# A change to a kernel

A Trainium2 kernel in raw Bass. Each change is traced through the code before it is run; then its result is given, and at the end why.

## The inputs

From the reference program:

~~~python
kernel_name = 'mk_dlrm_tower_d1_rec_r8_c9d72b'
~~~

The reference program's inputs, by name, type and shape:

~~~text
dense_ctx: float32 [1024, 16]
ids: int32 [1024, 39]
tbl_0: float32 [1000, 16]
tbl_1: float32 [1000, 16]
tbl_2: float32 [1250, 16]
tbl_3: float32 [125000, 16]
tbl_4: float32 [12500, 16]
tbl_5: float32 [1000, 16]
tbl_6: float32 [12500, 16]
tbl_7: float32 [1250, 16]
tbl_8: float32 [1000, 16]
tbl_9: float32 [1250, 16]
tbl_10: float32 [1250, 16]
tbl_11: float32 [1000, 16]
tbl_12: float32 [1000, 16]
tbl_13: float32 [125000, 16]
tbl_14: float32 [1000, 16]
tbl_15: float32 [1250, 16]
tbl_16: float32 [125000, 16]
tbl_17: float32 [1000, 16]
tbl_18: float32 [1250, 16]
tbl_19: float32 [125000, 16]
tbl_20: float32 [1000, 16]
tbl_21: float32 [12500, 16]
tbl_22: float32 [1000, 16]
tbl_23: float32 [1250, 16]
tbl_24: float32 [1250, 16]
tbl_25: float32 [12500, 16]
tbl_26: float32 [1250, 16]
tbl_27: float32 [125000, 16]
tbl_28: float32 [125000, 16]
tbl_29: float32 [125000, 16]
tbl_30: float32 [12500, 16]
tbl_31: float32 [1250, 16]
tbl_32: float32 [125000, 16]
tbl_33: float32 [125000, 16]
tbl_34: float32 [1000, 16]
tbl_35: float32 [1000, 16]
tbl_36: float32 [125000, 16]
tbl_37: float32 [1250, 16]
tbl_38: float32 [12500, 16]
W_top1: float32 [272, 512]
b_top1: float32 [512]
W_top2: float32 [512, 256]
b_top2: float32 [256]
W_top3: float32 [256, 1]
L0_rec_w0: float32 [1521, 128]
L0_rec_b0: float32 [128]
L0_rec_w1: float32 [4992, 128]
L0_rec_b1: float32 [128]
L0_rec_w2: float32 [4992, 128]
L0_rec_b2: float32 [128]
~~~

## The kernel

This version passes the check below.

~~~python
from contextlib import ExitStack
import numpy as np
import concourse.bass as bass
from concourse import mybir
ALU = mybir.AluOpType
ACT = mybir.ActivationFunctionType
F32 = mybir.dt.float32
F32R = mybir.dt.float32r
I32 = mybir.dt.int32
P = 128
F = 39
D = 16
S = 128
BATCH = 1024
POINTS = BATCH * D
BLOCK_SAMPLES = P // D
QBLOCKS = 4
QPOINTS = QBLOCKS * P
QUADS = POINTS // QPOINTS
QSAMPLES = QBLOCKS * BLOCK_SAMPLES
SEGQ = 8
SEGMENTS = QUADS // SEGQ
SEGB = SEGQ * QSAMPLES
DISTS = F // 2 + 1
DT = 3
TILES = -(-DISTS // DT)
ROWS = DT * F
LAST_ROWS = (DISTS - (TILES - 1) * DT) * F
GROUPS = 10
GW = 4 * S
FX = F + 1
RING = 5
PARTS = P // F
LROWS = PARTS * F
LOOKUPS = -(-QSAMPLES // PARTS)
H1, H2 = 512, 256
ACT_GROUPS = (0, 2, 4, 5, 7, 9)
DVE_GROUPS = {1: 0, 3: 2, 6: 5, 8: 7}
SLOT = {0: 0, 4: 1, 2: 2, 5: 3, 7: 4, 9: 5}
NA, ND, SLOTS = len(ACT_GROUPS), len(DVE_GROUPS), len(SLOT)
STORED = 16 * 2 * PARTS
CHAIN = 4
LOOKS = (range(0), range(0, 2), range(2, 8), range(8, LOOKUPS))
EARLY = 3
XD_AHEAD = QBLOCKS
def bass_dlrm_cin_tower(nc, t):
    with ExitStack() as ctx:
        def sb(name, shape, dt=F32):
            return ctx.enter_context(nc.sbuf_tensor(name, shape, dt))
        def psum(name, shape):
            return ctx.enter_context(nc.psum_tensor(name, shape, F32))
        def sem(name):
            return ctx.enter_context(nc.semaphore(name))
        ident = sb("ident", [P, P])
        mask = sb("mask", [P, BLOCK_SAMPLES])
        idx = sb("idx", [LROWS, QUADS * LOOKUPS], I32)
        idx_raw = sb("idx_raw", [LROWS, QUADS * LOOKUPS], I32)
        idx_now = sb("idx_now", [LROWS, LOOKUPS], I32)
        base = sb("base", [LROWS, 1])
        looked = sb("looked", [LROWS, LOOKUPS, D])
        fields = sb("fields", [ROWS, QPOINTS])
        pairs = sb("pairs", [P, TILES, QPOINTS])
        w0 = sb("w0", [ROWS, TILES, S])
        w0t = sb("w0t", [ROWS, TILES, S])
        w1h = sb("w1h", [P, F * S], F32R)
        w1l = sb("w1l", [P, F * S], F32R)
        w2 = sb("w2", [P, F, S])
        b0 = sb("b0", [P, 1])
        b2 = sb("b2", [P, 1])
        b2x = sb("b2x", [P, 1])
        x = sb("x", [P, QBLOCKS, FX])
        v32 = sb("v32", [P, QPOINTS])
        vh = sb("vh", [P, QPOINTS], F32R)
        vl = sb("vl", [P, QPOINTS], F32R)
        m = sb("m", [P, 2, SLOTS, GW])
        r = sb("r", [P, 2, SLOTS // 2, GW])
        y = sb("y", [P, 2, S])
        xd = sb("xd", [P, XD_AHEAD, FX, BLOCK_SAMPLES])
        g = sb("g", [P, FX, SEGB])
        z1 = sb("z1", [P, BATCH])
        z2 = sb("z2", [P, BATCH])
        bt1 = sb("bt1", [P, H1 // P])
        bt2 = sb("bt2", [P, H2 // P])
        wt3 = sb("wt3", [P, H2 // P])
        w1raw = g[:].rearrange("p i b -> p (i b)")[:, 0:F * S]
        idx_f = r[0:LROWS, 0, 0, 0:QUADS * LOOKUPS]
        wt1 = pairs[:, 0:2, :]
        wt2 = pairs[:, 2:4, :].rearrange("p a (c n) -> p (a c) n", n=H2)
        wt1d = pairs[0:D, 4, :]
        dense = pairs[0:D, 5:7, :]
        hidden = m[:].rearrange("p a c n -> p (a c) n")
        h1 = hidden[:, 0:8, :].rearrange("p (a f) n -> p a f n", a=2)
        h2 = hidden[:, 8:12, :].rearrange("p (a f) n -> p a f n", a=2)
        out_row = r[0:1, 0, 0:2, :]
        pt = psum("pt", [P, RING, GW])
        pv = psum("pv", [P, QPOINTS])
        pg = psum("pg", [P, GW])
        px = psum("px", [P, GW])
        pxt = px[:, 0:QBLOCKS * F].rearrange("p (c i) -> p c i", i=F)
        pz = px[:, SEGB:2 * SEGB]
        idx_in = sem("idx_in")
        consts_in = sem("consts_in")
        w0_in = sem("w0_in")
        w1_in = sem("w1_in")
        w2_in = sem("w2_in")
        mlp_in = sem("mlp_in")
        prep = sem("prep")
        idx_ready = sem("idx_ready")
        w0_ready = sem("w0_ready")
        w1h_ready = sem("w1h_ready")
        w1l_ready = sem("w1l_ready")
        b2_ready = sem("b2_ready")
        idx_staged = sem("idx_staged")
        looked_up = sem("looked_up")
        xt_stored = sem("xt_stored")
        fields_in = sem("fields_in")
        pairs_in = [sem(f"pairs_in{i}") for i in range(TILES)]
        pairs_ready = sem("pairs_ready")
        pairs_used = sem("pairs_used")
        xt_turned = sem("xt_turned")
        x_one = sem("x_one")
        x_ready = sem("x_ready")
        vh_ready = sem("vh_ready")
        v32_ready = sem("v32_ready")
        vl_ready = sem("vl_ready")
        t_ready = sem("t_ready")
        act_scaled = sem("act_scaled")
        dve_scaled = sem("dve_scaled")
        pool_added = sem("pool_added")
        chain = sem("chain")
        xd_ready = sem("xd_ready")
        g_made = sem("g_made")
        g_kept = sem("g_kept")
        l2_done = sem("l2_done")
        z_kept = sem("z_kept")
        z1_kept = sem("z1_kept")
        h_made = sem("h_made")
        h_kept = sem("h_kept")
        out_done = sem("out_done")
        xt_dram = t["xt"]
        block = ctx.enter_context(nc.Block())
        @block.sync
        def _(sp):
            sp.dma_start(idx_raw[:], t["ids"]).then_inc(idx_in, 16)
            sp.dma_start(base[:], t["base"]).then_inc(idx_in, 16)
            sp.dma_start(w0[:], t["w0"]).then_inc(w0_in, 16)
            sp.dma_start(w0t[:], t["w0t"]).then_inc(w0_in, 16)
            sp.dma_start(ident[:], t["ident"]).then_inc(consts_in, 16)
            sp.dma_start(mask[:], t["mask"]).then_inc(consts_in, 16)
            sp.dma_start(b0[:], t["b0"]).then_inc(consts_in, 16)
            sp.dma_start(b2[:], t["b2"]).then_inc(consts_in, 16)
            sp.dma_start(w1raw.rearrange("p (i s) -> p i s", s=S), t["w1"].rearrange("(i j) s -> j i s", j=S)).then_inc(w1_in, 16)
            for half in range(2):
                sp.dma_start(m[:, half, SLOT[GROUPS - 1], 3 * S:4 * S], t["b1"].partition_broadcast(P)).then_inc(consts_in, 16)
            def store(q):
                sp.wait_ge(looked_up, (q + 1) * (16 * LOOKUPS))
                for part in range(PARTS):
                    n = min(LOOKUPS, QSAMPLES - part * LOOKUPS)
                    src = looked[part * F:(part + 1) * F, 0:n, :].rearrange("f c d -> f (c d)")
                    for copy in range(2):
                        dst = xt_dram[copy * F:(copy + 1) * F, bass.ds(q * QPOINTS + part * (LOOKUPS * D), n * D)]
                        sp.dma_start(dst, src).then_inc(xt_stored, 16)
            def load(q):
                sp.wait_ge(xt_stored, (q + 1) * STORED)
                sp.wait_ge(pairs_ready, q * TILES + 1)
                sp.wait_ge(xt_turned, q + 1)
                cols = bass.ds(q * QPOINTS, QPOINTS)
                for rep in range(DT):
                    sp.dma_start(fields[rep * F:(rep + 1) * F, :], xt_dram[0:F, cols]).then_inc(fields_in, 16)
                for tile in range(TILES):
                    sp.wait_ge(pairs_used, q * TILES + tile + 1)
                    for kk in range(DT if tile < TILES - 1 else LAST_ROWS // F):
                        k = tile * DT + kk
                        sp.dma_start(pairs[kk * F:(kk + 1) * F, tile, :], xt_dram[k:k + F, cols]).then_inc(pairs_in[tile], 16)
            store(0)
            sp.dma_start(w2[:], t["w2"].rearrange("(i j) s -> j i s", j=S)).then_inc(w2_in, 16)
            sp.dma_start(bt1[:], t["bt1"]).then_inc(mlp_in, 16)
            sp.dma_start(bt2[:], t["bt2"]).then_inc(mlp_in, 16)
            sp.dma_start(wt3[:], t["wt3"]).then_inc(mlp_in, 16)
            with sp.Fori(0, QUADS - 1) as q:
                load(q)
                store(q + 1)
            load(QUADS - 1)
            sp.wait_ge(pairs_used, (QUADS + 1) * TILES)
            sp.dma_start(wt1, t["wt1"].rearrange("(c p) n -> p c n", p=P)).then_inc(mlp_in, 16)
            sp.dma_start(wt1d, t["wt1d"]).then_inc(mlp_in, 16)
            sp.dma_start(dense.rearrange("p a n -> p (a n)"), t["dense"]).then_inc(mlp_in, 16)
            sp.dma_start(wt2, t["wt2"].rearrange("(c p) n -> p c n", p=P)).then_inc(mlp_in, 16)
            sp.wait_ge(h_kept, 2 * (H1 + H2) // P + 2)
            sp.dma_start(t["out"], out_row.rearrange("p a n -> p (a n)")).then_inc(out_done, 16)
            sp.wait_ge(out_done, 16)
        @block.gpsimd
        def _(pool):
            pool.sem_inc(pool_added, 4)
            pool.wait_ge(idx_ready, 1)
            def stage(q, first=False):
                if not first:
                    pool.wait_ge(xt_stored, q * STORED)
                nc.gpsimd.tensor_copy(idx_now[:], idx[:, bass.ds(q * LOOKUPS, LOOKUPS)]).then_inc(idx_staged, 1)
            def lookups(which):
                for n in which:
                    nc.gpsimd.indirect_dma_start(
                        out=looked[:, n, :], out_offset=None, in_=t["tables"],
                        in_offset=bass.IndirectOffsetOnAxis(ap=idx_now[:, n:n + 1], axis=0),
                    ).then_inc(looked_up, 16)
            def diagonal(q, c):
                b = q * QBLOCKS + c
                pool.wait_ge(x_ready, q * 2 + (3 if c < 3 else 4))
                pool.wait_ge(g_made, b + 1)
                nc.gpsimd.tensor_tensor(
                    xd[:, c, :, :], x[:, c, :].unsqueeze(2).to_broadcast([P, FX, BLOCK_SAMPLES]),
                    mask[:].unsqueeze(1).to_broadcast([P, FX, BLOCK_SAMPLES]), ALU.mult).then_inc(xd_ready, 1)
            def add(q, c):
                par, b = c % 2, q * QBLOCKS + c
                pool.wait_ge(act_scaled, b * NA + NA + 4)
                pool.wait_ge(dve_scaled, b * ND + ND + 3)
                pool.wait_ge(chain, b * CHAIN + 2)
                nc.gpsimd.tensor_tensor(r[:, par, 0:2, :], m[:, par, 0:2, :], m[:, par, 2:4, :], ALU.add).then_inc(pool_added, 1)
                pool.wait_ge(pool_added, b * 2 + 5)
                nc.gpsimd.tensor_tensor(r[:, par, 0, :], r[:, par, 0, :], r[:, par, 1, :], ALU.add).then_inc(pool_added, 1)
            for q in range(3):
                stage(q, first=(q == 0))
                pool.wait_ge(idx_staged, q + 1)
                lookups(range(LOOKUPS))
            pool.wait_ge(consts_in, 96)
            pool.wait_ge(x_one, 1)
            def quad(q, look):
                for c in range(QBLOCKS):
                    diagonal(q, c)
                    if look and c == 1:
                        pool.wait_ge(idx_staged, q + 4)
                    add(q, c)
                    if look and c == 0:
                        stage(q + 3)
                    if look:
                        lookups(LOOKS[c])
            with pool.Fori(0, QUADS - 3) as q:
                quad(q, True)
            with pool.Fori(QUADS - 3, QUADS) as q:
                quad(q, False)
        @block.tensor
        def _(pe):
            pe.sem_inc(g_made, XD_AHEAD)
            pe.sem_inc(pairs_used, TILES)
            pe.sem_inc(xt_turned, 1)
            def layer0(q, between=None):
                pe.wait_ge(fields_in, (q + 1) * 16 * DT)
                pe.wait_ge(x_ready, q * 2 + 2)
                for c in range(QBLOCKS):
                    mm = pe.transpose(px[:, c * F:c * F + ROWS], fields[:, c * P:(c + 1) * P], ident[0:ROWS, 0:ROWS])
                mm.then_inc(xt_turned, 1)
                pe.wait_ge(v32_ready, q * 2 + 2)
                pe.wait_ge(vh_ready, q * 2 + 2)
                for tile in range(TILES):
                    if tile == 3 and between:
                        between()
                    rows = ROWS if tile < TILES - 1 else LAST_ROWS
                    pe.wait_ge(pairs_ready, q * TILES + tile + 2)
                    mm = pe.matmul(pv[:, :], w0[0:rows, tile, :], pairs[0:rows, tile, :],
                                   start=(tile == 0), stop=(tile == TILES - 1))
                    mm.then_inc(pairs_used, 1)
            def layer1(q, c, between=None):
                b = q * QBLOCKS + c
                pe.wait_ge(vh_ready, q * 2 + (3 if c < 3 else 4))
                pe.wait_ge(vl_ready, q * 2 + (1 if c < 3 else 2))
                pts = slice(c * P, (c + 1) * P)
                for n in range(GROUPS):
                    if n == RING and between:
                        between()
                    last = (n + RING) % GROUPS
                    before = b if n >= RING else b - 1
                    if last in ACT_GROUPS:
                        pe.wait_ge(act_scaled, before * NA + NA + ACT_GROUPS.index(last) + 1)
                    else:
                        pe.wait_ge(dve_scaled, before * ND + ND + list(DVE_GROUPS).index(last) + 1)
                    cols = slice(n * GW, min((n + 1) * GW, F * S))
                    w = cols.stop - cols.start
                    out = pt[:, n % RING, 0:w]
                    pe.matmul(out, vh[:, pts], w1h[:, cols], start=True, stop=False)
                    pe.matmul(out, vh[:, pts], w1l[:, cols], start=False, stop=False)
                    pe.matmul(out, vl[:, pts], w1h[:, cols], start=False, stop=True).then_inc(t_ready, 1)
            def gram(q, c):
                par, b = c % 2, q * QBLOCKS + c
                pe.wait_ge(chain, b * CHAIN + 3 * CHAIN)
                pe.wait_ge(xd_ready, b + 1)
                pe.wait_ge(g_kept, b + 1)
                pe.matmul(pg[:, 0:FX * BLOCK_SAMPLES], y[:, par, :],
                          xd[:, c, :, :].rearrange("p i b -> p (i b)"), start=True, stop=True).then_inc(g_made, 1)
            def layer2(seg):
                pe.wait_ge(w2_in, 16)
                pe.wait_ge(g_kept, (seg + 1) * (SEGQ * QBLOCKS) + 1)
                pe.wait_ge(z_kept, seg + 1)
                for i in range(F):
                    mm = pe.matmul(pz, w2[:, i, :], g[:, i, :], start=(i == 0), stop=(i == F - 1))
                mm.then_inc(l2_done, 1)
            def quad(q, more):
                layer1(q, 2, lambda: gram(q, 0))
                if more:
                    layer0(q + 1, lambda: gram(q, 1))
                    layer1(q, 3, lambda: gram(q, 2))
                    layer1(q + 1, 0)
                    layer1(q + 1, 1, lambda: gram(q, 3))
                else:
                    layer1(q, 3, lambda: gram(q, 1))
                    gram(q, 2)
                    gram(q, 3)
            pe.wait_ge(consts_in, 96)
            pe.wait_ge(w0_ready, 1)
            layer0(0)
            pe.wait_ge(w1h_ready, 1)
            pe.wait_ge(w1l_ready, 1)
            layer1(0, 0)
            layer1(0, 1)
            with pe.Fori(0, SEGMENTS - 1) as seg:
                with pe.Fori(0, SEGQ) as k:
                    quad(seg * SEGQ + k, True)
                layer2(seg)
            with pe.Fori(QUADS - SEGQ, QUADS - 1) as q:
                quad(q, True)
            quad(QUADS - 1, False)
            layer2(SEGMENTS - 1)
            pe.wait_ge(mlp_in, 7 * 16)
            pe.wait_ge(z_kept, SEGMENTS + 1)
            pe.wait_ge(z1_kept, SEGMENTS)
            for half in range(2):
                cols = slice(half * 512, (half + 1) * 512)
                for f in range(H1 // P):
                    out = pt[:, f, :]
                    fs = slice(f * P, (f + 1) * P)
                    if half:
                        pe.wait_ge(h_kept, f + 1)
                    pe.matmul(out, wt1[:, 0, fs], z1[:, cols], start=True, stop=False)
                    pe.matmul(out, wt1[:, 1, fs], z2[:, cols], start=False, stop=False)
                    pe.matmul(out, wt1d[:, fs], dense[:, half, :], start=False, stop=True).then_inc(h_made, 1)
            kept = 2 * H1 // P
            for half in range(2):
                for f in range(H2 // P):
                    pe.wait_ge(h_kept, kept)
                    out = pt[:, 2 * half + f, :]
                    for c in range(H1 // P):
                        mm = pe.matmul(out, wt2[:, c, f * P:(f + 1) * P], h1[:, half, c, :],
                                       start=(c == 0), stop=(c == H1 // P - 1))
                    mm.then_inc(h_made, 1)
            kept += 2 * H2 // P
            for half in range(2):
                pe.wait_ge(h_kept, kept)
                out = (pv if half else pg)[0:1, :]
                for c in range(H2 // P):
                    mm = pe.matmul(out, wt3[:, c:c + 1], h2[:, half, c, :], start=(c == 0), stop=(c == H2 // P - 1))
                mm.then_inc(h_made, 1)
        @block.scalar
        def _(act):
            act.sem_inc(act_scaled, NA)
            act.sem_inc(g_kept, 1)
            act.sem_inc(z_kept, 1)
            act.sem_inc(x_ready, 2)
            act.sem_inc(v32_ready, 2)
            act.sem_inc(vh_ready, 2)
            act.wait_ge(consts_in, 96)
            nc.scalar.activation(b2x[:], b2[:], ACT.Copy, scale=float(D)).then_inc(b2_ready, 1)
            act.wait_ge(w1_in, 16)
            nc.scalar.activation(w1h[:], w1raw, ACT.Copy).then_inc(w1h_ready, 1)
            def keep(q, part, first=False):
                blocks = slice(0, 3) if part == 0 else slice(3, 4)
                pts = slice(blocks.start * P, blocks.stop * P)
                before = q * QBLOCKS - (1 if part == 0 else 0)
                act.wait_ge(xt_turned, q + 2)
                if not first:
                    act.wait_ge(dve_scaled, before * ND + ND)
                    act.wait_ge(xd_ready, before)
                    act.wait_ge(act_scaled, before * NA + NA)
                nc.scalar.activation(x[:, blocks, 0:F], pxt[:, blocks, :], ACT.Copy).then_inc(x_ready, 1)
                act.wait_ge(pairs_used, (q + 2) * TILES)
                if not first:
                    act.wait_ge(t_ready, before * GROUPS)
                    act.wait_ge(vl_ready, q * 2)
                nc.scalar.activation(vh[:, pts], pv[:, pts], ACT.Identity, bias=b0[:, 0:1]).then_inc(vh_ready, 1)
                nc.scalar.activation(v32[:, pts], pv[:, pts], ACT.Identity, bias=b0[:, 0:1]).then_inc(v32_ready, 1)
            def scale(q, c):
                par, b = c % 2, q * QBLOCKS + c
                act.wait_ge(x_ready, q * 2 + (3 if c < 3 else 4))
                act.wait_ge(pool_added, b * 2 + 1)
                act.wait_ge(chain, b * CHAIN + 1)
                for n in ACT_GROUPS:
                    act.wait_ge(t_ready, b * GROUPS + n + 1)
                    fs = range(4 * n, min(4 * n + 4, F))
                    for i in fs:
                        s = slice((i % 4) * S, (i % 4 + 1) * S)
                        ins = nc.scalar.activation(m[:, par, SLOT[n], s], pt[:, n % RING, s], ACT.Copy, scale=x[:, c, i:i + 1])
                    ins.then_inc(act_scaled, 1)
            def keep_g(q, c, k):
                b = q * QBLOCKS + c
                act.wait_ge(g_made, b + XD_AHEAD + 1)
                nc.scalar.activation(g[:, :, bass.ds(k * QSAMPLES + c * BLOCK_SAMPLES, BLOCK_SAMPLES)],
                                     pg[:, 0:FX * BLOCK_SAMPLES].rearrange("p (i b) -> p i b", i=FX),
                                     ACT.Copy).then_inc(g_kept, 1)
            def quad(q, k, more):
                scale(q, 2)
                keep_g(q, 0, k)
                if more:
                    keep_g(q, 1, k)
                    keep(q + 1, 0)
                    scale(q, 3)
                    keep_g(q, 2, k)
                    keep(q + 1, 1)
                    scale(q + 1, 0)
                    scale(q + 1, 1)
                    keep_g(q, 3, k)
                else:
                    scale(q, 3)
                    keep_g(q, 1, k)
                    keep_g(q, 2, k)
                    keep_g(q, 3, k)
            def keep_z(seg):
                act.wait_ge(g_kept, (seg + 1) * (SEGQ * QBLOCKS) + 1)
                nc.scalar.activation(z1[:, bass.ds(seg * SEGB, SEGB)], g[:, F, :], ACT.Copy).then_inc(z1_kept, 1)
                act.wait_ge(l2_done, seg + 1)
                nc.scalar.activation(z2[:, bass.ds(seg * SEGB, SEGB)], pz, ACT.Identity, bias=b2x[:, 0:1]).then_inc(z_kept, 1)
            act.wait_ge(x_one, 1)
            keep(0, 0, first=True)
            keep(0, 1, first=True)
            act.wait_ge(b2_ready, 1)
            scale(0, 0)
            scale(0, 1)
            with act.Fori(0, SEGMENTS - 1) as seg:
                with act.Fori(0, SEGQ) as k:
                    quad(seg * SEGQ + k, k, True)
                keep_z(seg)
            with act.Fori(QUADS - SEGQ, QUADS - 1) as q:
                quad(q, q - (QUADS - SEGQ), True)
            quad(QUADS - 1, SEGQ - 1, False)
            keep_z(SEGMENTS - 1)
            act.wait_ge(mlp_in, 7 * 16)
            made = 0
            for layer, (hid, width, bias, bank) in enumerate(((h1, H1, bt1, 0), (h2, H2, bt2, 1))):
                for half in range(2):
                    for f in range(width // P):
                        made += 1
                        act.wait_ge(h_made, made)
                        src = pt[:, f if layer == 0 else 2 * half + f, :]
                        nc.scalar.activation(hid[:, half, f, :], src, ACT.Relu, bias=bias[:, f:f + 1]).then_inc(h_kept, 1)
            for half in range(2):
                act.wait_ge(h_made, made + 1 + half)
                nc.scalar.activation(out_row[:, half, :], (pv if half else pg)[0:1, :], ACT.Copy).then_inc(h_kept, 1)
        @block.vector
        def _(dve):
            dve.sem_inc(dve_scaled, ND)
            dve.sem_inc(chain, 2 * CHAIN)
            dve.sem_inc(pairs_ready, 1)
            nc.vector.memset(x[:, :, F:FX], 1.0).then_inc(x_one, 1)
            dve.wait_ge(idx_in, 32)
            nc.vector.tensor_copy(idx_f, idx_raw[:]).then_inc(prep, 1)
            dve.wait_ge(prep, 1)
            nc.vector.tensor_scalar(idx[:], idx_f, base[:, 0:1], None, ALU.add).then_inc(idx_ready, 1)
            dve.wait_ge(w0_in, 32)
            nc.vector.tensor_tensor(w0[:], w0[:], w0t[:], ALU.add).then_inc(w0_ready, 1)
            dve.wait_ge(w1h_ready, 1)
            nc.vector.tensor_tensor(w1l[:], w1raw, w1h[:].bitcast(F32), ALU.subtract).then_inc(w1l_ready, 1)
            def product(q, tile):
                n = DT if tile < TILES - 1 else LAST_ROWS // F
                dve.wait_ge(fields_in, (q + 1) * (16 * DT))
                dve.wait_ge(pairs_in[tile], (q + 1) * (16 * n))
                nc.vector.tensor_tensor(pairs[0:n * F, tile, :], pairs[0:n * F, tile, :], fields[0:n * F, :],
                                        ALU.mult).then_inc(pairs_ready, 1)
            def split(q, part):
                pts = slice(0, 3 * P) if part == 0 else slice(3 * P, 4 * P)
                dve.wait_ge(v32_ready, q * 2 + part + 3)
                nc.vector.tensor_tensor(vl[:, pts], v32[:, pts], vh[:, pts].bitcast(F32), ALU.subtract).then_inc(vl_ready, 1)
            def scale(q, c, j):
                par, b = c % 2, q * QBLOCKS + c
                n, onto = list(DVE_GROUPS.items())[j]
                if j == 0:
                    dve.wait_ge(x_ready, q * 2 + (3 if c < 3 else 4))
                dve.wait_ge(act_scaled, b * NA + NA + ACT_GROUPS.index(onto) + 1)
                dve.wait_ge(t_ready, b * GROUPS + n + 1)
                for i in range(4):
                    s = slice(i * S, (i + 1) * S)
                    ins = nc.vector.scalar_tensor_tensor(
                        out=m[:, par, SLOT[onto], s], in0=pt[:, n % RING, s], scalar=x[:, c, 4 * n + i:4 * n + i + 1],
                        in1=m[:, par, SLOT[onto], s], op0=ALU.mult, op1=ALU.add)
                ins.then_inc(dve_scaled, 1)
            def add(q, c, step):
                par, b = c % 2, q * QBLOCKS + c
                rr = r[:, par, :, :]
                if step == 0:
                    dve.wait_ge(act_scaled, b * NA + 2 * NA)
                    dve.wait_ge(dve_scaled, b * ND + 2 * ND)
                    out, a, o = rr[:, 2, :], m[:, par, 4, :], m[:, par, 5, :]
                elif step == 1:
                    dve.wait_ge(pool_added, b * 2 + 6)
                    dve.wait_ge(chain, b * CHAIN + 2 * CHAIN + step)
                    out, a, o = rr[:, 2, :], rr[:, 2, :], rr[:, 0, :]
                else:
                    dve.wait_ge(chain, b * CHAIN + 2 * CHAIN + step)
                if step == 2:
                    out, a, o = rr[:, 2, 0:2 * S], rr[:, 2, 0:2 * S], rr[:, 2, 2 * S:4 * S]
                if step == 3:
                    dve.wait_ge(g_made, b + XD_AHEAD - 1)
                    out, a, o = y[:, par, :], rr[:, 2, 0:S], rr[:, 2, S:2 * S]
                nc.vector.tensor_tensor(out, a, o, ALU.add).then_inc(chain, 1)
            def scale_and_add(q, c, q_before, c_before):
                for j in range(ND):
                    scale(q, c, j)
                    add(q_before, c_before, j)
            def quad(q, more, products):
                scale_and_add(q, 2, q, 1)
                if more:
                    for step in range(CHAIN):
                        add(q, 2, step)
                    for tile in range(EARLY if products else 0):
                        product(q + 2, tile)
                    split(q + 1, 0)
                    for j in range(ND):
                        scale(q, 3, j)
                        if products and EARLY + j < TILES:
                            product(q + 2, EARLY + j)
                    split(q + 1, 1)
                    scale_and_add(q + 1, 0, q, 3)
                    scale_and_add(q + 1, 1, q + 1, 0)
                else:
                    scale_and_add(q, 3, q, 2)
                    for step in range(CHAIN):
                        add(q, 3, step)
            for tile in range(TILES):
                product(0, tile)
            split(0, 0)
            split(0, 1)
            dve.wait_ge(consts_in, 96)
            for j in range(ND):
                scale(0, 0, j)
            for tile in range(TILES):
                product(1, tile)
            scale_and_add(0, 1, 0, 0)
            with dve.Fori(0, QUADS - 2) as q:
                quad(q, True, True)
            quad(QUADS - 2, True, False)
            quad(QUADS - 1, False, False)
def _pair_rows():
    direct = -np.ones((DT, F, TILES), np.int64)
    swapped = direct.copy()
    for k in range(DISTS):
        tile, kk = divmod(k, DT)
        for i in range(F):
            j = (i + k) % F
            direct[kk, i, tile] = i * F + j
            if k:
                swapped[kk, i, tile] = j * F + i
    return direct.reshape(ROWS, TILES), swapped.reshape(ROWS, TILES)
def kernel(**inputs):
    import concourse.bacc as _bacc
    from concourse.bass_utils import run_bass_kernel_spmd as _run
    def at(name):
        return np.asarray(inputs[name])
    tables = [at(f"tbl_{f}") for f in range(F)]
    starts = np.cumsum([0] + [tb.shape[0] for tb in tables[:-1]])
    assert starts[-1] + tables[-1].shape[0] < 1 << 24
    w0 = at("L0_rec_w0")
    w0x = np.concatenate([w0, np.zeros((1, S), w0.dtype)])
    direct, swapped = _pair_rows()
    ids = np.zeros((QUADS, PARTS * LOOKUPS, F), np.int32)
    ids[:, 0:QSAMPLES] = at("ids").reshape(QUADS, QSAMPLES, F)
    ids = ids.reshape(QUADS, PARTS, LOOKUPS, F).transpose(1, 3, 0, 2)
    arrays = {
        "tables": np.concatenate(tables),
        "ids": ids.reshape(LROWS, QUADS * LOOKUPS),
        "base": np.tile(starts, PARTS).astype(np.float32).reshape(LROWS, 1),
        "ident": np.eye(P, dtype=np.float32),
        "mask": np.repeat(np.eye(BLOCK_SAMPLES, dtype=np.float32), D, axis=0),
        "w0": w0x[direct],
        "w0t": w0x[swapped],
        "w1": at("L0_rec_w1"),
        "w2": at("L0_rec_w2"),
        "b0": at("L0_rec_b0").reshape(S, 1),
        "b1": at("L0_rec_b1").reshape(S),
        "b2": at("L0_rec_b2").reshape(S, 1),
        "dense": at("dense_ctx").T,
        "wt1": at("W_top1")[0:2 * S],
        "wt1d": at("W_top1")[2 * S:],
        "wt2": at("W_top2"),
        "wt3": at("W_top3").reshape(H2 // P, P).T,
        "bt1": at("b_top1").reshape(H1 // P, P).T,
        "bt2": at("b_top2").reshape(H2 // P, P).T,
    }
    arrays = {k: np.ascontiguousarray(a) for k, a in arrays.items()}
    nc = _bacc.Bacc("TRN2", target_bir_lowering=False, num_devices=1)
    t = {k: nc.dram_tensor(k + "_dram", a.shape, mybir.dt.from_np(a.dtype), kind="ExternalInput").ap()
         for k, a in arrays.items()}
    t["out"] = nc.dram_tensor("out_dram", (1, BATCH), F32, kind="ExternalOutput").ap()
    t["xt"] = nc.dram_tensor("xt_dram", (2 * F, POINTS), F32, kind="Internal").ap()
    bass_dlrm_cin_tower(nc, t)
    res = _run(nc, [{k + "_dram": a for k, a in arrays.items()}], core_ids=[0])
    return res.results[0]["out_dram"].reshape(BATCH, 1)
~~~

## The check

Each version is built for the chip and then run in the instruction-level simulator with its race detector on. The run must end, and the outputs must be finite and agree with the reference within bounds. A version can fail by a data race, a semaphore race, a deadlock, NaN or inf, wrong values, a read of memory that it has not written, or a refusal by the build. The simulator fills memory that was never written with NaN and refuses most reads of bytes that still belong to an earlier tile. The race detector takes semaphore waits and drains, with what follows from them, as order. Queue order serves between TensorE's matmuls and transposes, except in the row-tile case below; on another engine it does not order a compute instruction's write after an earlier compute instruction's read, whatever the distance. It also counts as data races, when nothing orders them, two engines on one PSUM bank and 32-partition quadrant, reads included; two matmuls from different row tiles of one tiling mode into one bank and quadrant; and two Pool instructions in which different Q7 cores both read or both write the same 16 partitions, the cores being counted from each operand's start partition. A wait on an engine's compute instruction covers its earlier compute instructions. Most reads of SBUF or PSUM bytes last written under another tensor's name are refused, padding included.

## Change 1, to the kernel above

~~~diff
--- before.py
+++ after.py
@@ -286,10 +286,12 @@
                 pe.wait_ge(g_kept, b + 1)
                 pe.matmul(pg[:, 0:FX * BLOCK_SAMPLES], y[:, par, :],
                           xd[:, c, :, :].rearrange("p i b -> p (i b)"), start=True, stop=True).then_inc(g_made, 1)
-            def layer2(seg):
+            def layer2(seg, more):
                 pe.wait_ge(w2_in, 16)
                 pe.wait_ge(g_kept, (seg + 1) * (SEGQ * QBLOCKS) + 1)
                 pe.wait_ge(z_kept, seg + 1)
+                if more:
+                    pe.wait_ge(x_ready, (seg + 1) * (SEGQ * 2) + 4)
                 for i in range(F):
                     mm = pe.matmul(pz, w2[:, i, :], g[:, i, :], start=(i == 0), stop=(i == F - 1))
                 mm.then_inc(l2_done, 1)
@@ -314,11 +316,11 @@
             with pe.Fori(0, SEGMENTS - 1) as seg:
                 with pe.Fori(0, SEGQ) as k:
                     quad(seg * SEGQ + k, True)
-                layer2(seg)
+                layer2(seg, True)
             with pe.Fori(QUADS - SEGQ, QUADS - 1) as q:
                 quad(q, True)
             quad(QUADS - 1, False)
-            layer2(SEGMENTS - 1)
+            layer2(SEGMENTS - 1, False)
             pe.wait_ge(mlp_in, 7 * 16)
             pe.wait_ge(z_kept, SEGMENTS + 1)
             pe.wait_ge(z1_kept, SEGMENTS)
@@ -360,28 +362,31 @@
             nc.scalar.activation(b2x[:], b2[:], ACT.Copy, scale=float(D)).then_inc(b2_ready, 1)
             act.wait_ge(w1_in, 16)
             nc.scalar.activation(w1h[:], w1raw, ACT.Copy).then_inc(w1h_ready, 1)
-            def keep(q, part, first=False):
+            def keep_x(q, part, first=False):
                 blocks = slice(0, 3) if part == 0 else slice(3, 4)
-                pts = slice(blocks.start * P, blocks.stop * P)
-                before = q * QBLOCKS - (1 if part == 0 else 0)
+                before = q * QBLOCKS - 1 + part
                 act.wait_ge(xt_turned, q + 2)
                 if not first:
                     act.wait_ge(dve_scaled, before * ND + ND)
                     act.wait_ge(xd_ready, before)
                     act.wait_ge(act_scaled, before * NA + NA)
                 nc.scalar.activation(x[:, blocks, 0:F], pxt[:, blocks, :], ACT.Copy).then_inc(x_ready, 1)
+            def keep_v(q, part, first=False):
+                pts = slice(0, 3 * P) if part == 0 else slice(3 * P, 4 * P)
+                before = q * QBLOCKS - 1 + part
                 act.wait_ge(pairs_used, (q + 2) * TILES)
                 if not first:
                     act.wait_ge(t_ready, before * GROUPS)
                     act.wait_ge(vl_ready, q * 2)
                 nc.scalar.activation(vh[:, pts], pv[:, pts], ACT.Identity, bias=b0[:, 0:1]).then_inc(vh_ready, 1)
                 nc.scalar.activation(v32[:, pts], pv[:, pts], ACT.Identity, bias=b0[:, 0:1]).then_inc(v32_ready, 1)
-            def scale(q, c):
+            def scale(q, c, groups=ACT_GROUPS):
                 par, b = c % 2, q * QBLOCKS + c
-                act.wait_ge(x_ready, q * 2 + (3 if c < 3 else 4))
-                act.wait_ge(pool_added, b * 2 + 1)
-                act.wait_ge(chain, b * CHAIN + 1)
-                for n in ACT_GROUPS:
+                if 0 in groups:
+                    act.wait_ge(x_ready, q * 2 + (3 if c < 3 else 4))
+                    act.wait_ge(pool_added, b * 2 + 1)
+                    act.wait_ge(chain, b * CHAIN + 1)
+                for n in groups:
                     act.wait_ge(t_ready, b * GROUPS + n + 1)
                     fs = range(4 * n, min(4 * n + 4, F))
                     for i in fs:
@@ -399,13 +404,16 @@
                 keep_g(q, 0, k)
                 if more:
                     keep_g(q, 1, k)
-                    keep(q + 1, 0)
-                    scale(q, 3)
+                    scale(q, 3, ACT_GROUPS[0:2])
+                    keep_x(q + 1, 0)
+                    keep_v(q + 1, 0)
+                    scale(q, 3, ACT_GROUPS[2:])
                     keep_g(q, 2, k)
-                    keep(q + 1, 1)
                     scale(q + 1, 0)
+                    keep_x(q + 1, 1)
                     scale(q + 1, 1)
                     keep_g(q, 3, k)
+                    keep_v(q + 1, 1)
                 else:
                     scale(q, 3)
                     keep_g(q, 1, k)
@@ -417,8 +425,9 @@
                 act.wait_ge(l2_done, seg + 1)
                 nc.scalar.activation(z2[:, bass.ds(seg * SEGB, SEGB)], pz, ACT.Identity, bias=b2x[:, 0:1]).then_inc(z_kept, 1)
             act.wait_ge(x_one, 1)
-            keep(0, 0, first=True)
-            keep(0, 1, first=True)
+            for part in range(2):
+                keep_x(0, part, first=True)
+                keep_v(0, part, first=True)
             act.wait_ge(b2_ready, 1)
             scale(0, 0)
             scale(0, 1)
@@ -509,14 +518,15 @@
                         add(q, 2, step)
                     for tile in range(EARLY if products else 0):
                         product(q + 2, tile)
-                    split(q + 1, 0)
                     for j in range(ND):
                         scale(q, 3, j)
+                        if j == 1:
+                            split(q + 1, 0)
                         if products and EARLY + j < TILES:
                             product(q + 2, EARLY + j)
-                    split(q + 1, 1)
                     scale_and_add(q + 1, 0, q, 3)
                     scale_and_add(q + 1, 1, q + 1, 0)
+                    split(q + 1, 1)
                 else:
                     scale_and_add(q, 3, q, 2)
                     for step in range(CHAIN):
~~~

### Trace

1. The diff in order.
 - `layer2(seg, more)`: new PE wait on `x_ready` at `(seg + 1) * (SEGQ * 2) + 4`, except for the last segment; it guards bank `px`.
 - Two call sites pass `True` and `False`.
 - ACT `keep` splits into `keep_x` (`px` to `x`, `x_ready`) and `keep_v` (`pv` to `vh`, `v32`).
 - ACT `scale` takes `groups`; its three opening waits run only with group 0.
 - ACT `quad`: `keep_x`/`keep_v(q+1,0)` sit inside `scale(q,3)`; `keep_x(q+1,1)` follows `scale(q+1,0)`; `keep_v(q+1,1)` comes last.
 - The ACT prologue becomes a loop over `part`.
 - DVE `quad`: `split(q+1,0)` moves behind `scale(q,3,1)`; `split(q+1,1)` moves to the end.

2. Constants: QUADS 32, SEGMENTS 4, TILES 7, NA 6, ND 4. After `keep_x(q,0)` and `keep_x(q,1)`, `x_ready` is 2q+3 and 2q+4; `vh_ready` and `v32_ready` count likewise. `vl_ready` becomes 2q+1 and 2q+2. `before = q * QBLOCKS - 1 + part` gives 4q-1 and 4q, the same as the removed formula. The prologue loop gives the old order.

3. Does the new `layer2` wait ever get its value? For seg 0 it asks for 20. The next quad is q'=8, and `keep_x(8,1)` brings `x_ready` to 2+2·8+2 = 20. ACT runs that in `quad(7)`, before `keep_g(7,3)`, which precedes `keep_z(0)`. Seg 2 asks for 52, met by `keep_x(24,1)`. That instruction needs `xt_turned`, DVE and Pool scaling of the previous quad, none of which needs `layer2`. No cycle here.

4. Is bank `px` safe? `pz = px[:, SEGB:2 * SEGB]` is columns 256 to 511 and the transposes use columns up to 3·39+117 = 234, the same 2 KiB bank. The Trainium skill's PSUM page counts disjoint columns of one bank and quadrant as a collision, so ACT's `pxt` read must not meet PE's `layer2`. The x_ready wait of step 3 orders it; `g_kept` at 33 also lies behind `keep_x(8,1)` on ACT. In the other direction, `layer0(q+2)` transposes wait for `x_ready` 2(q+2)+2 = 2q+6, which is `keep_x(q+1,1)`. Closed.

5. Can the next segment's transposes meet `keep_z` reading `pz`? With `keep_v(8,1)` now ahead of `keep_z(0)`, the waits inside `layer0(9)` do not cover it. But PE first runs `layer1(8,2)`, whose group 5 waits `act_scaled` for group 0 of the same block, `before = b`. ACT performs that in `scale(8,2)`, after `keep_z(0)` in its queue, and a wait on an engine's compute instruction covers its earlier compute instructions. The order holds.

6. Is `x` overwritten too early? `keep_x(q+1,0)` has before = 4q+3: `dve_scaled` (4q+3)·4+4, `xd_ready` 4q+3 and `act_scaled` (4q+3)·6+6 all mean blocks through (q,2). It writes `x[:, 0:3]`; the interrupted `scale(q,3)` reads `x[:, 3]`. `keep_x(q+1,1)` has before = 4q+4, so (q,3) is finished on ACT, DVE and Pool. At q=0 the numbers are 3 and 4 blocks; at q=30, 123 and 124. Closed.

7. `pv`, `vh`, `v32`, `vl`. `layer0(q+2)` waits `v32_ready` and `vh_ready` at 2q+6, which is `keep_v(q+1,1)`, so the late `pv` read is covered. `keep_v(q+1,0)` waits `t_ready` (4q+3)·10, so `layer1` through (q,2) has finished with `vh[:, 0:384]`, and `vl_ready` 2q+2, so both earlier splits are read out. `keep_v(q+1,1)` waits `t_ready` (4q+4)·10, through (q,3). Each split waits `v32_ready` 2(q+1)+part+3, published after those PE reads, so `vl` is not overwritten under a matmul.

8. Does the skip of the three waits in `scale(q, 3, ACT_GROUPS[2:])` expose `m` or `x`? The first call with groups 0 and 2 made them earlier on the same queue, for the same `par` and block. The `act_scaled` counts still rise in the order of ACT_GROUPS, one block at a time, so `ACT_GROUPS.index(last) + 1` keeps its meaning.

9. Deadlock inside `scale(q,3)`? PE order is `layer1(q,2)`, `layer0(q+1)`, `layer1(q,3)`. Groups 0 to 4 of (q,3) need only scaling of (q,2), so ACT's groups 0 and 2 start. Then `keep_x`/`keep_v(q+1,0)` need `xt_turned` and `pairs_used` (q+3)·7, both from `layer0(q+1)`, already ahead in PE. `layer0(q+1)` with `gram(q,1)` at tile 3 needs `chain` of (q,1), done in DVE's first call, and `g_kept` of (q,0). PE groups 5 to 8 of (q,3) need ACT 0, DVE 1, ACT 2, DVE 3: DVE j=0 and j=1 wait only for ACT indices 0 and 1, run before the split. Group 9 needs ACT group 4, after `keep_v`. DVE's split waits for `keep_v(q+1,0)`, which waits for no (q,3) scaling on DVE. No cycle. The three EARLY products need loads behind `layer0(q+1)`, which is ahead too.

10. Deadlock at the tail? `layer1(q+1,0)` needs `vh` 2q+5 and `vl` 2q+3, from `keep_v(q+1,0)` and the split after j=1: available. `keep_x(q+1,1)` needs DVE's (q,3) scaling and Pool's `diagonal(q,3)`; the latter needs `x_ready` 2q+4, old `g_made`, and `add(q,2)`. None needs `scale(q+1,1)`. `keep_g(q,3)` needs `gram(q,3)`, which needs chain steps from `scale_and_add(q+1,0,q,3)` and groups 0 to 4 of `layer1(q+1,1)`. `keep_v(q+1,1)` follows and DVE's last split waits only for it. Then `layer1(q+1,3)` in the next quad asks `vl` 2q+4, already published.

11. Ends. `quad(30, True, False)` on DVE still makes both splits, since `if j == 1` does not depend on `products`. `quad(31)` uses whole `scale(q,3)` on ACT with the waits. `layer2(3, False)` has no further transposes pending; `keep_x(31,1)` is covered by `g_kept`. The final matmul into `pv` follows `h_kept`, behind every `keep_v` on ACT. No operand, shape or allocation changes.

12. Weighing: the riskiest new access is the late `pxt` read of `keep_x(q+1,1)` beside `layer2` in bank `px`; `pe.wait_ge(x_ready, (seg + 1) * (SEGQ * 2) + 4)` closes it. The moved self-waits and the split after j=1 form no cycle in the counts run. The forecast is that the version passes, with a missed dependency in the interleaving as the remaining doubt.

Verdict before the run: it passes the check (chance of passing: 92 in 100).

### Result

The version passed the check.

## Why change 1 passed

A near version failed with a data race:

~~~text
PsumBankConflict: PSUM bank conflict (core 0): PE WRITE(px) and the earlier Activation READ(px) both use PSUM bank 7, partitions 0-31, and nothing orders them: the earlier instruction is Activation instruction #868 and engine PE is only synchronized with Activation instructions through #867.
Prior Instruction I-2240 : ACT Activation wait:S[act_scaled]>=R[Activation_tmp_2237] out=[dt.float32@x_set+120:[[160, 128], [1, 39]]] in=[dt.float32@px_set+117:[[512, 128], [1, 39]], 0, 1, 0] func=ActivationFunctionType.Copy  update:S[x_ready]++1
[cut]
~~~

From that version to this one (the hunks that bear on the fault; one other is left out):

~~~diff
--- before.py
+++ after.py
@@ -287,8 +287,10 @@
                 pe.matmul(pg[:, 0:FX * BLOCK_SAMPLES], y[:, par, :],
                           xd[:, c, :, :].rearrange("p i b -> p (i b)"), start=True, stop=True).then_inc(g_made, 1)
-            def layer2(seg):
+            def layer2(seg, more):
                 pe.wait_ge(w2_in, 16)
                 pe.wait_ge(g_kept, (seg + 1) * (SEGQ * QBLOCKS) + 1)
                 pe.wait_ge(z_kept, seg + 1)
+                if more:
+                    pe.wait_ge(x_ready, (seg + 1) * (SEGQ * 2) + 4)
                 for i in range(F):
                     mm = pe.matmul(pz, w2[:, i, :], g[:, i, :], start=(i == 0), stop=(i == F - 1))
@@ -315,9 +317,9 @@
                 with pe.Fori(0, SEGQ) as k:
                     quad(seg * SEGQ + k, True)
-                layer2(seg)
+                layer2(seg, True)
             with pe.Fori(QUADS - SEGQ, QUADS - 1) as q:
                 quad(q, True)
             quad(QUADS - 1, False)
-            layer2(SEGMENTS - 1)
+            layer2(SEGMENTS - 1, False)
             pe.wait_ge(mlp_in, 7 * 16)
             pe.wait_ge(z_kept, SEGMENTS + 1)
@@ -361,8 +363,7 @@
             act.wait_ge(w1_in, 16)
             nc.scalar.activation(w1h[:], w1raw, ACT.Copy).then_inc(w1h_ready, 1)
-            def keep(q, part, first=False):
+            def keep_x(q, part, first=False):
                 blocks = slice(0, 3) if part == 0 else slice(3, 4)
-                pts = slice(blocks.start * P, blocks.stop * P)
-                before = q * QBLOCKS - (1 if part == 0 else 0)
+                before = q * QBLOCKS - 1 + part
                 act.wait_ge(xt_turned, q + 2)
                 if not first:
@@ -371,4 +372,7 @@
                     act.wait_ge(act_scaled, before * NA + NA)
                 nc.scalar.activation(x[:, blocks, 0:F], pxt[:, blocks, :], ACT.Copy).then_inc(x_ready, 1)
+            def keep_v(q, part, first=False):
+                pts = slice(0, 3 * P) if part == 0 else slice(3 * P, 4 * P)
+                before = q * QBLOCKS - 1 + part
                 act.wait_ge(pairs_used, (q + 2) * TILES)
                 if not first:
@@ -402,11 +406,13 @@
                     keep_g(q, 1, k)
                     scale(q, 3, ACT_GROUPS[0:2])
-                    keep(q + 1, 0)
+                    keep_x(q + 1, 0)
+                    keep_v(q + 1, 0)
                     scale(q, 3, ACT_GROUPS[2:])
                     keep_g(q, 2, k)
                     scale(q + 1, 0)
+                    keep_x(q + 1, 1)
                     scale(q + 1, 1)
                     keep_g(q, 3, k)
-                    keep(q + 1, 1)
+                    keep_v(q + 1, 1)
                 else:
                     scale(q, 3)
~~~

The easiest place to break was `px`. Transposes write columns 0 to 233, ACT copies them out through `pxt`, and `layer2` accumulates in `pz`, columns 256 to 511 of the same 2 KiB bank. The check counts two engines on one bank and 32-partition quadrant as a race. The Trainium skill's PSUM page says disjoint columns of a bank still collide.

In the near version `quad` ran `keep_g(q, 3, k)` and then `keep(q + 1, 1)`. `layer2(0)` waited for `g_kept` 33, which `keep_g(7,3)` supplies, and nothing later on ACT. The message fits: PE is synchronized through #867, and #868 is the unordered read. Its `px_set+117` and `x_set+120` are block 3, so part 1 of `keep`. That #867 is the `keep_g` copy is likely, not printed.

This version closes it twice. `keep_x(q + 1, 1)` now precedes `keep_g(q, 3, k)`, so `g_kept` covers the read. `pe.wait_ge(x_ready, (seg + 1) * (SEGQ * 2) + 4)` also names it: 20 for segment 0, reached by `keep_x(8,1)`. In the original kernel `keep(q + 1, 1)` stood before `keep_g(q, 3, k)`, which protected it. The `x_ready` wait alone: not run.

On a chip. No chip run of this version is shown, and a pass in the simulator leaves that open.

The trace in hindsight. The forecast was right. Step 4 decided it: it found the shared bank and both orders, the `x_ready` wait and `g_kept` at 33. Step 3's values recount to 20 and 52.

Step 5 is false in "With `keep_v(8,1)` now ahead of `keep_z(0)`": before the change `keep(8,1)`, with its `vh` and `v32` writes, also ran in `quad(7)`, ahead of `keep_z(0)`. Its closing line stands: group 5 of `layer1(8,2)` waits for `scale(8,2)`, which follows `keep_z(0)` on ACT.

The pass settles step 12's doubt about the interleaving in the simulator: the orders of steps 9 and 10 did not deadlock there. No step rested on left-out lines.

To carry over. When a copy out of a PSUM bank moves later on its engine's queue, check whether another engine writing other columns of that bank relied on a semaphore from an instruction the copy now follows. Recount which earlier instructions that wait still covers.
